# A change to a kernel

A Trainium2 kernel in raw Bass. Each change is traced through the code before it is run; then its result is given, and at the end why.

## The inputs

From the reference program:

~~~python
kernel_name = 'mk_perceiver_d1_seqx_r2_e9bed4'
~~~

The reference program's inputs, by name, type and shape:

~~~text
x: float32 [4, 128, 512]
ctx_1024: float32 [4, 2048, 512]
L0_xattn_Wq: float32 [512, 1024]
L0_xattn_bq: float32 [1024]
L0_xattn_Wk: float32 [512, 1024]
L0_xattn_bk: float32 [1024]
L0_xattn_Wv: float32 [512, 1024]
L0_xattn_bv: float32 [1024]
L0_xattn_Wo: float32 [1024, 512]
L0_xattn_bo: float32 [512]
L0_attn_head_mask: float32 [16]
L0_attn_qkv_w: float32 [1536, 512]
L0_attn_qkv_b: float32 [1536]
L0_attn_fc_w: float32 [512, 512]
L0_attn_fc_b: float32 [512]
L0_ffn_sim_matrix: float32 [512, 16]
L0_ffn_gates: float32 [16]
L0_ffn_q_proj: float32 [16, 512, 128]
L0_ffn_k_proj: float32 [16, 512, 128]
L0_ffn_v_proj: float32 [16, 512, 128]
L0_ffn_o_proj: float32 [16, 128, 512]
~~~

## The kernel

This version passes the check below. Parts that the changes do not touch are left out, as marked.

~~~python
from contextlib import ExitStack
import concourse.bass as bass
from concourse import mybir
F32 = mybir.dt.float32
F32R = mybir.dt.float32r
ALU = mybir.AluOpType
ACT = mybir.ActivationFunctionType
AX = mybir.AxisListType
P = 128
BANK = 512
EPS = 1e-5
class Shapes:
    def __init__(self, x, ctx, gates):
        self.NB, self.TQ, self.D = x.shape
        self.S = ctx.shape[1]
        self.C = self.D // P
        self.E = gates.shape[0]
        self.H, self.HD = 16, 64
        self.HW = self.H * self.HD
        self.NP = self.H // 2
# ... lines 21 to 24 left out
def make_identity(nc, pool, ident, sem):
    nc.gpsimd.memset(ident[:], 0.0).then_inc(sem, 1)
    pool.wait_ge(sem, 1)
    nc.gpsimd.affine_select(out=ident[:], in_=ident[:], compare_op=ALU.not_equal, fill=1.0, base=0,
                            pattern=[[-1, P]], channel_multiplier=1).then_inc(sem, 1)
def alias(nc, name, shape, at):
    return nc.alloc_sbuf_tensor_at(name, shape, F32, offset=at)
# ... lines 32 to 34 left out
    def __init__(self, ctx, nc, name, per, base=1):
        self.sem, self.per, self.base = ctx.enter_context(nc.semaphore(name)), per, base
class Shared:
    def __init__(self, ctx, nc, Z):
        sb = lambda name, shape, dt=F32: ctx.enter_context(nc.sbuf_tensor(name, shape, dt))
        self.ident = sb("ident", [P, P])
# ... lines 41 to 54 left out
        self.ln = [ctx.enter_context(nc.semaphore("e_" + n)) for n in LN_STEPS]
class CrossShared:
    def __init__(self, ctx, nc, Z):
        sb = lambda name, shape, dt=F32: ctx.enter_context(nc.sbuf_tensor(name, shape, dt))
# ... lines 59 to 71 left out
VB = 6
# ... lines 73 to 75 left out
def load_pair(sp, Z, M, X, wk_s, q_s, b, i):
    sp.dma_start(M.wk[:, i % 2].bitcast(F32), wk_s[i]).then_inc(X.wk_in[i % 2].sem, 16)
    for half in range(2):
        for h in range(2):
            sp.dma_start(X.q[half * Z.HD:(half + 1) * Z.HD, i % 2, h].bitcast(F32),
                         q_s[:, i, h * Z.HD:(h + 1) * Z.HD, b * P:(b + 1) * P].rearrange("l d t -> d l t")
# ... lines 82 to 84 left out
def ctx_transpose(nc, Z, M, X, ps, s, n, bank):
    for c in range(Z.C):
        mm = nc.tensor.transpose(ps[:, bank, c * P:(c + 1) * P], M.craw[:, n // 2, n % 2, c * P:(c + 1) * P], M.ident[:])
    mm.then_inc(X.ring_psum.sem, 1)
def ctx_hi(nc, Z, X, ps, s, n, bank):
    at = (4 * s + n) * P
    nc.scalar.copy(X.ctxT[:, 0, :, at:at + P], ps[:, bank].rearrange("p (c t) -> p c t", c=Z.C)).then_inc(X.chi_done.sem, 1)
def ctx_lo(nc, Z, X, ps, s, n, bank):
    at = (4 * s + n) * P
    nc.vector.tensor_tensor(X.ctxT[:, 1, :, at:at + P], ps[:, bank].rearrange("p (c t) -> p c t", c=Z.C),
                            X.ctxT[:, 0, :, at:at + P].bitcast(F32), ALU.subtract).then_inc(X.ring_out.sem, 1)
def prepare(nc, Z, M, X, x, ctx_in, Wq, bq, Wk, Wv, bo, wk_s, wv_s, q_s):
    NB, C, NP, D, HW, NC = Z.NB, Z.C, Z.NP, Z.D, Z.HW, Z.NC
    TOK = NB * P
    W = 2 * C
    XB, QB, CB = 0, 2, 4
    with ExitStack() as ctx:
        sb = lambda name, shape, dt=F32: ctx.enter_context(nc.sbuf_tensor("a_" + name, shape, dt))
        sem = lambda name: ctx.enter_context(nc.semaphore("a_" + name))
        ps = ctx.enter_context(nc.psum_tensor("a_ps", [P, 8, BANK], F32))
# ... lines 105 to 158 left out
        def _(pool):
            pool.dma_start(bqT[:], bq.rearrange("(j p) -> p j", p=P), allow_slow_non_contiguous=True).then_inc(bq_in, 16)
            pool.dma_start(bo_b[:], bo.rearrange("(a d) -> a d", a=1).broadcast_to([P, D])).then_inc(bo_in, 16)
            make_identity(nc, pool, M.ident, id_ready)
# ... lines 163 to 166 left out
            for units, _, pairs in TURNS:
# ... lines 168 to 171 left out
                for m in units:
                    n, c = divmod(m, C)
# ... lines 174 to 178 left out
        def _(pe):
            pe.wait_ge(id_ready, 2)
            for b in range(NB):
# ... lines 182 to 184 left out
                for c in range(C):
                    mm = nc.tensor.transpose(ps[:, XB + b % 2, c * P:(c + 1) * P], xn[:, b, c * P:(c + 1) * P], M.ident[:])
# ... lines 187 to 205 left out
        def weight_parts(m):
            n, c = divmod(m, C)
            if n == 0:
                return [(slice(0, HW), whi[:, m % 2], wlo[:, m % 2])]
            return [(slice(0, BANK), M.wv[:, 0, c], M.wv[:, 1, c]),
                    (slice(BANK, HW), whi[:, m % 2, :BANK], wlo[:, m % 2, :BANK])]
        @block.scalar
        def _(act):
            def store_w(m):
                n, c = divmod(m, C)
# ... lines 216 to 227 left out
            for units, chunks, pairs in TURNS + [([], [], [])]:
# ... lines 229 to 231 left out
                for j in pairs:
# ... lines 233 to 235 left out
                    nc.scalar.activation(qhi[:, j % 2], ps[:, QB + j % 2, :TOK], ACT.Identity,
                                         bias=bqT[:, j:j + 1]).then_inc(qhi_done, 1)
                for m in units:
# ... lines 239 to 241 left out
                    for cols, hi, _ in weight_parts(m):
                        ins = nc.scalar.copy(hi, w[:, m % 4, cols])
                    ins.then_inc(whi_done, 1)
# ... lines 245 to 248 left out
        def _(dve):
            layer_norm_stats(nc, dve, xs, lambda b: dve.wait_ge(x_in, 16), stats, mv, ln, NB)
            layer_norm_apply(nc, dve, xs, xn, (mv, var, std, rstd), ln, NB)
            for b in range(NB):
                dve.wait_ge(xT_psum, b + 1)
                nc.vector.tensor_copy(xnT[:, :, b * P:(b + 1) * P],
                                      ps[:, XB + b % 2].rearrange("p (c t) -> p c t", c=C)).then_inc(xT_done, 1)
            dve.wait_ge(bq_in, 16)
            for units, chunks, pairs in TURNS:
# ... lines 258 to 260 left out
                for j in pairs:
                    dve.wait_ge(qhi_done, j + 1)
                    nc.vector.scalar_tensor_tensor(qlo[:, j % 2], ps[:, QB + j % 2, :TOK], bqT[:, j:j + 1],
                                                   qhi[:, j % 2].bitcast(F32), ALU.add, ALU.subtract).then_inc(qlo_done, 1)
                for m in units:
                    dve.wait_ge(whi_done, m + 1)
                    for cols, hi, lo in weight_parts(m):
                        ins = nc.vector.tensor_tensor(lo, w[:, m % 4, cols], hi.bitcast(F32), ALU.subtract)
                    ins.then_inc(wlo_done, 1)
# ... lines 270 to 277 left out
def layer_norm_apply(nc, dve, xs, xn, tiles, sems, NB):
# ... lines 279 to 283 left out
    nc.vector.reciprocal(rstd[:], std[:]).then_inc(rstd_done, 1)
    dve.wait_ge(rstd_done, 1)
    for b in range(NB):
        nc.vector.tensor_scalar(xn[:, b], xs[:, b], mv[:, b, 0:1], rstd[:, b:b + 1],
                                ALU.subtract, ALU.mult).then_inc(xn_done, 1)
def cross_attention(nc, Z, M, X, ctx_in, bk, bv, Wo, wk_s, wv_s, q_s, late_loads):
    NB, C, NP, S, SB, NC, D, HD, HALF = Z.NB, Z.C, Z.NP, Z.S, Z.SB, Z.NC, Z.D, Z.HD, Z.HALF
    SCALE = HD ** -0.5
    STEPS = NP * SB
    LAG_SCORE, LAG_EXP, LAG_WEIGH = 1, 5, 6
    LAST = STEPS + LAG_WEIGH
    ROUNDS = 2 * SB
    KB, QB, TB, OB = 0, 2, 3, 5
# ... lines 297 to 307 left out
    ring_at = {item: at for at, item in enumerate(x for t in range(LAST + 1) for x in issued[t])}
# ... lines 309 to 311 left out
    with ExitStack() as ctx:
        sb = lambda name, shape, dt=F32: ctx.enter_context(nc.sbuf_tensor("b_" + name, shape, dt))
        ps = ctx.enter_context(nc.psum_tensor("b_ps", [P, 8, BANK], F32))
        ctxT, wk, wv, q, wo, ident = X.ctxT, M.wk, M.wv, X.q, X.wo, M.ident
        V = sb("V", [P, NC, BANK])
        kst = sb("kst", [P, 2, 2, BANK], F32R)
        prob = sb("prob", [P, 2, 2, S])
        pT = sb("pT", [P, 2, 4, P])
# ... lines 320 to 324 left out
        negm = sb("negm", [P, 2, 2])
        sums = sb("sums", [P, 2, 2, SB])
        total = sb("total", [P, 2])
        rinv = sb("rinv", [P, 2, 2])
        rb = sb("rb", [P, P])
        scaled = sb("scaled", [P, P])
        sem = lambda name, per: Count(ctx, nc, "b_" + name, per)
        k_psum = sem("k_psum", STEPS)
        qk_psum = sem("qk_psum", 2 * STEPS)
        t_psum = sem("t_psum", NP * ROUNDS)
# ... lines 335 to 337 left out
        exp_done = sem("exp_done", 2 * STEPS)
# ... lines 339 to 345 left out
        rinv_done = sem("rinv_done", NP)
# ... lines 347 to 389 left out
        def _(pe):
# ... lines 391 to 397 left out
            def project(t, first, last):
                i, s = divmod(t, SB)
# ... lines 400 to 415 left out
            def transpose_round(b, i, r):
                n = i * ROUNDS + r
                reach(pe, exp_done, b, 2 * (i * SB + r // 2) + 2)
                reach(pe, (te_done, to_done)[r % 2], b, n // 2)
                for m in range(4):
                    c, h = 2 * r + m // 2, m % 2
                    mm = nc.tensor.transpose(ps[:, TB + r % 2, m * P:(m + 1) * P],
                                             prob[:, i % 2, h, c * P:(c + 1) * P], ident[:])
                mm.then_inc(t_psum.sem, 1)
            def weigh_round(b, i, r):
# ... lines 426 to 430 left out
                for m in range(4):
                    c, h = 2 * r + m // 2, m % 2
                    col = (i % HALF * 2 + h) * HD
                    mm = nc.tensor.matmul(ps[h * HD:(h + 1) * HD, OB, 0:P], V[:, c, col:col + HD], pT[:, r % 2, m],
                                          start=c == 0, stop=c == NC - 1)
                mm.then_inc(pv_done.sem, 1)
            def spread_rinv(b, i):
                reach(pe, rinv_done, b, i + 1)
                reach(pe, pv_done, b, (i + 1) * ROUNDS)
                for h in range(2):
                    mm = nc.tensor.matmul(ps[h * HD:(h + 1) * HD, OB, P:2 * P],
                                          rinv[:, i % 2, h:h + 1].broadcast_to([P, HD]), ident[:], start=True, stop=True)
                mm.then_inc(r_psum.sem, 1)
            def ring_item(b, item):
                (kind, g, n), at = item, ring_at[item]
                bank = VB + at % 2
                reach(pe, ring_out, b, at - 1)
# ... lines 448 to 463 left out
            start(pe, k_psum, qk_psum, t_psum, pv_done, r_psum)
# ... lines 465 to 499 left out
        def _(act):
            start(act, khi_done, exp_done, te_done)
            act.wait_ge(bias_in, 32)
            with act.Fori(0, NB) as b:
                for t in range(LAST + 1):
                    w = t - LAG_WEIGH
                    if 0 <= w < STEPS:
                        n = w // SB * ROUNDS + w % SB * 2
                        reach(act, t_psum, b, n + 1)
                        reach(act, pv_done, b, n - 1)
                        nc.scalar.copy(pT[:, 0], ps[:, TB].rearrange("p (m t) -> p m t", m=4)).then_inc(te_done.sem, 1)
                    e = t - LAG_EXP
                    if 0 <= e < STEPS:
                        i, s = divmod(e, SB)
                        if s == 0:
                            reach(act, negm_done, b, i + 1)
                            reach(act, rinv_done, b, i - 1)
                        for h in range(2):
                            p = prob[:, i % 2, h, s * BANK:(s + 1) * BANK]
                            nc.scalar.activation(p, p, ACT.Exp, bias=negm[:, i % 2, h:h + 1], scale=SCALE,
                                                 accum_out=sums[:, i % 2, h, s:s + 1]).then_inc(exp_done.sem, 1)
                    if t < STEPS:
                        reach(act, k_psum, b, t + 1)
                        reach(act, qk_psum, b, 2 * (t - 1))
                        for h in range(2):
                            rows = slice(h * HD, (h + 1) * HD)
                            nc.scalar.activation(kst[rows, t % 2, h], ps[rows, KB + t % 2], ACT.Identity,
                                                 bias=bkT[rows, t // SB:t // SB + 1]).then_inc(khi_done.sem, 1)
                    for kind, g, n in issued[t]:
                        if kind == "ctx":
                            at = ctx_index(g, n)
                            reach(act, ring_psum, b, at + 1)
                            ctx_hi(nc, Z, X, ps, g, n, VB + at % 2)
        @block.vector
        def _(dve):
            start(dve, klo_done, qk_out, mt_done, negm_done, to_done, total_done, rinv_done, rb_done, o_free, attn_done)
            dve.wait_ge(bias_in, 32)
            with dve.Fori(0, NB) as b:
                for t in range(LAST + 1):
                    w = t - LAG_WEIGH
                    if w >= SB and w % SB == 0:
# ... lines 541 to 547 left out
                        nc.vector.tensor_tensor(scaled[:], ps[:, OB, 0:P], rb[:], ALU.mult).then_inc(o_free.sem, 1)
                        reach(dve, o_free, b, i + 1)
                        nc.vector.tensor_scalar(attnT[:, i], scaled[:], bvT[:, i:i + 1], None, ALU.add).then_inc(attn_done.sem, 1)
                    if 0 <= w < STEPS:
                        n = w // SB * ROUNDS + w % SB * 2 + 1
                        reach(dve, t_psum, b, n + 1)
                        reach(dve, pv_done, b, n - 1)
                        nc.vector.tensor_copy(pT[:, 1], ps[:, TB + 1].rearrange("p (m t) -> p m t", m=4)).then_inc(to_done.sem, 1)
                    if 0 <= w < STEPS and w % SB == SB - 1:
                        i = w // SB
                        reach(dve, exp_done, b, 2 * SB * (i + 1))
                        nc.vector.tensor_reduce(total[:], sums[:, i % 2], AX.X, ALU.add).then_inc(total_done.sem, 1)
                        reach(dve, total_done, b, i + 1)
                        reach(dve, r_psum, b, i - 1)
                        nc.vector.reciprocal(rinv[:, i % 2], total[:]).then_inc(rinv_done.sem, 1)
                        reach(dve, rinv_done, b, i + 1)
                    e = t - LAG_SCORE
                    if 0 <= e < STEPS:
                        i, s = divmod(e, SB)
                        for h in range(2):
                            reach(dve, qk_psum, b, 2 * e + h + 1)
                            reach(dve, t_psum, b, ROUNDS * (i - 2) + 2 * (s + 1))
                            if s == 0:
                                reach(dve, negm_done, b, i - 1)
                            nc.vector.tensor_scalar(prob[:, i % 2, h, s * BANK:(s + 1) * BANK], ps[:, QB], 1.0, None,
                                                    ALU.mult, ALU.max, accum_out=mx[:, i % 2, h, s:s + 1]).then_inc(qk_out.sem, 1)
                        if s == SB - 1:
                            reach(dve, qk_out, b, 2 * (e + 1))
                            nc.vector.tensor_reduce(mt[:], mx[:, i % 2], AX.X, ALU.max).then_inc(mt_done.sem, 1)
                            reach(dve, mt_done, b, i + 1)
                            nc.vector.tensor_scalar(negm[:, i % 2], mt[:], -SCALE, None, ALU.mult).then_inc(negm_done.sem, 1)
                            reach(dve, negm_done, b, i + 1)
                    if t < STEPS:
                        for h in range(2):
                            rows, other = slice(h * HD, (h + 1) * HD), slice((1 - h) * HD, (2 - h) * HD)
                            reach(dve, khi_done, b, 2 * t + h + 1)
                            nc.vector.scalar_tensor_tensor(kst[other, t % 2, h], ps[rows, KB + t % 2],
                                                           bkT[rows, t // SB:t // SB + 1], kst[rows, t % 2, h].bitcast(F32),
                                                           ALU.add, ALU.subtract).then_inc(klo_done.sem, 1)
                    for item in issued[t]:
                        (kind, g, n), at = item, ring_at[item]
                        bank = VB + at % 2
# ... lines 590 to 593 left out
                        reach(dve, ring_psum, b, at + 1)
# ... lines 595 to 597 left out
                        else:
                            reach(dve, ring_out, b, at)
                            rows = M.x2[:, bass.ds(b * D, D)]
                            nc.vector.tensor_tensor(rows, ps[:, bank], rows, ALU.add).then_inc(ring_out.sem, 1)
SELF_HD = 32
def load_rows(sp, Z, M, qkv_w, fc_w, part):
    G = P // SELF_HD
    for t in ((0, 1), (2,), ())[part]:
        for r in range(G):
            sp.dma_start(M.w_rows[r * SELF_HD:(r + 1) * SELF_HD, t * G:(t + 1) * G],
                         qkv_w.rearrange("(g r t d) c -> r t d g c", g=G, r=G, t=3)[r, t]).then_inc(M.rows_in[part], 16)
    if part == 2:
        sp.dma_start(M.w_rows[:, 3 * G:], fc_w.rearrange("(m p) c -> p m c", p=P)).then_inc(M.rows_in[part], 16)
def load_tile(sp, Z, M, projections, m):
    t, eg = divmod(m, 4)
    for i in range(4):
        if t < 3:
            dst = M.w_tiles[:, m % 4, i].rearrange("p (e h) -> p e h", e=4)
            src = projections[t][eg * 4:(eg + 1) * 4, i * P:(i + 1) * P].rearrange("e p h -> p e h")
        else:
            dst, src = M.w_tiles[:, m % 4, i], projections[t][eg * 4 + i]
        sp.dma_start(dst, src).then_inc(M.tile_in[m % 4], 16)
def self_attention(nc, Z, M, head_mask, qkv_b, fc_b, gates, projections):
    NB, C, D = Z.NB, Z.C, Z.D
    H, HD = 16, SELF_HD
    G = P // HD
    TILES = 4 * G
# ... lines 625 to 632 stand in the diff
        ps = ctx.enter_context(nc.psum_tensor("c_ps", [P, 8, BANK], F32))
        x2 = M.x2[:].rearrange("p (b d) -> p b d", b=NB)
        ident = M.ident
        whi, wlo = sb("whi", [P, C, 4 * D], F32R), sb("wlo", [P, C, 4 * D], F32R)
        fb_b = sb("fb_b", [P, D])
        bv_b = sb("bv_b", [P, H, HD])
        hm_b = sb("hm_b", [P, H])
        bqk = sb("bqk", [P, 2, G])
        hmT = sb("hmT", [P, 2, G])
        xn = sb("xn", [P, NB, D])
        xhi, xlo = sb("xhi", [P, C, TOK], F32R), sb("xlo", [P, C, TOK], F32R)
# ... lines 644 to 655 stand in the diff
        small_in = sem("small_in")
        ln = [sem(n) for n in LN_STEPS]
        wt_psum, whi_done, wlo_done = sem("wt_psum"), sem("whi_done"), sem("wlo_done")
        xT_psum, xhi_done, xlo_done = sem("xT_psum"), sem("xhi_done"), sem("xlo_done")
# ... lines 660 to 668 stand in the diff
        @block.sync
        def _(sp):
            for m, rows in enumerate((2 * G, 2 * G, 3 * G, 4 * G)):
                sp.wait_ge(wt_psum, rows)
                load_tile(sp, Z, M, projections, m)
        @block.gpsimd
        def _(pool):
            for r in range(G):
                rows = slice(r * HD, (r + 1) * HD)
                for t in range(2):
                    pool.dma_start(bqk[rows, t], qkv_b.rearrange("(g r t d) -> r t d g", g=G, r=G, t=3)[r, t],
                                   allow_slow_non_contiguous=True).then_inc(small_in, 16)
                pool.dma_start(hmT[rows, 1], head_mask.rearrange("(g r) -> r g", g=G)[r:r + 1].broadcast_to([HD, G]),
                               allow_slow_non_contiguous=True).then_inc(small_in, 16)
            pool.dma_start(fb_b[:], fc_b.rearrange("(a d) -> a d", a=1).broadcast_to([P, D])).then_inc(small_in, 16)
            pool.dma_start(hm_b[:], head_mask.rearrange("(a d) -> a d", a=1).broadcast_to([P, H])).then_inc(small_in, 16)
            bias = qkv_b.rearrange("(a h t d) -> a h t d", a=1, t=3, d=HD)
            pool.dma_start(bv_b[:], bias[:, :, 2].broadcast_to([P, H, HD])).then_inc(small_in, 16)
            pool.dma_start(M.gate[:, 0], gates.rearrange("(a e) -> a e", a=1).broadcast_to([P, Z.E])).then_inc(small_in, 16)
            pool.wait_ge(small_in, SMALL)
# ... lines 689 to 694 stand in the diff
                if m in (0, 2 * G, 3 * G):
                    part = max(m // G - 1, 0)
                    pe.wait_ge(M.rows_in[part], (16 * 2 * G, 16 * G, 16)[part])
                if m >= 4:
                    pe.wait_ge(wlo_done, m - 3)
                for c in range(C):
                    mm = nc.tensor.transpose(ps[:, WB + m % 4, c * P:(c + 1) * P],
                                             M.w_rows[:, ORDER[m], c * P:(c + 1) * P], ident[:])
                mm.then_inc(wt_psum, 1)
            def passes(out, a, w):
                terms = [(i, j, c) for i, j in ((0, 0), (0, 1), (1, 0)) for c in range(C)]
                for n, (i, j, c) in enumerate(terms):
                    mm = nc.tensor.matmul(out, a(i, c), w(j, c), start=n == 0, stop=n == len(terms) - 1)
                return mm
            W, XT = (whi, wlo), (xhi, xlo)
            def project_qk(j):
                g, t = divmod(j, 2)
                pe.wait_ge(wlo_done, j + 1)
                if j >= 2:
                    pe.wait_ge(qk_done, j - 1)
                tile = (t * G + g) * P
                passes(ps[:, XB + j % 2], lambda i, c: W[i][:, c, tile:tile + P], lambda i, c: XT[i][:, c]
                       ).then_inc(qk_psum, 1)
            def project_v(b):
                pe.wait_ge(wlo_done, 3 * G)
                if b >= 2:
                    pe.wait_ge(vb_done, b - 1)
# ... lines 722 to 767 stand in the diff
                weight_tile(m)
            for b in range(NB):
                pe.wait_ge(ln[5], b + 1)
                if b >= 2:
                    pe.wait_ge(xlo_done, b - 1)
                for c in range(C):
                    mm = nc.tensor.transpose(ps[:, XB + b % 2, c * P:(c + 1) * P], xn[:, b, c * P:(c + 1) * P], ident[:])
                mm.then_inc(xT_psum, 1)
            for m in range(4, 2 * G):
                weight_tile(m)
            pe.wait_ge(xlo_done, NB)
# ... lines 779 to 785 stand in the diff
                    project_v(s)
                if 0 <= s - LAG < U:
                    transpose_probs(s - LAG)
                if 0 <= s - LAG - 1 < U:
# ... lines 790 to 797 stand in the diff
            def weight_hi(m):
                act.wait_ge(wt_psum, m + 1)
                tile = ORDER[m] * P
                nc.scalar.copy(whi[:, :, tile:tile + P], ps[:, WB + m % 4].rearrange("p (c e) -> p c e", c=C)
                               ).then_inc(whi_done, 1)
            for m in range(4):
                weight_hi(m)
            act.wait_ge(ln[2], 1)
            nc.scalar.activation(std[:], var[:], ACT.Sqrt).then_inc(ln[3], 1)
            for b in range(NB):
                act.wait_ge(xT_psum, b + 1)
                nc.scalar.copy(xhi[:, :, b * P:(b + 1) * P], ps[:, XB + b % 2].rearrange("p (c t) -> p c t", c=C)
# ... lines 810 to 831 stand in the diff
        @block.vector
        def _(dve):
            def weight_lo(m):
                dve.wait_ge(whi_done, m + 1)
                tile = ORDER[m] * P
                nc.vector.tensor_tensor(wlo[:, :, tile:tile + P], ps[:, WB + m % 4].rearrange("p (c e) -> p c e", c=C),
                                        whi[:, :, tile:tile + P].bitcast(F32), ALU.subtract).then_inc(wlo_done, 1)
            def v_tile(b):
                dve.wait_ge(v_psum, b + 1)
                if b >= 2:
                    dve.wait_ge(v_done, b - 1)
                nc.vector.tensor_tensor(vb[:, b % 2], ps[:, VB + b % 2].rearrange("p (h d) -> p h d", h=H), bv_b[:],
                                        ALU.add).then_inc(vb_done, 1)
                dve.wait_ge(vb_done, b + 1)
                nc.vector.tensor_tensor(v[:, b], vb[:, b % 2], hm_b[:, :, None].broadcast_to([P, H, HD]),
                                        ALU.mult).then_inc(v_done, 1)
            layer_norm_stats(nc, dve, x2, lambda b: None, stats, mv, ln, NB)
            layer_norm_apply(nc, dve, x2, xn, (mv, var, std, rstd), ln, NB)
            for m in range(4):
                weight_lo(m)
            for b in range(NB):
                dve.wait_ge(xhi_done, b + 1)
                nc.vector.tensor_tensor(xlo[:, :, b * P:(b + 1) * P], ps[:, XB + b % 2].rearrange("p (c t) -> p c t", c=C),
                                        xhi[:, :, b * P:(b + 1) * P].bitcast(F32), ALU.subtract).then_inc(xlo_done, 1)
            for m in range(4, 2 * G):
                weight_lo(m)
            dve.wait_ge(small_in, SMALL)
            nc.vector.tensor_scalar(hmT[:, 0], hmT[:, 1], HD ** -0.5, None, ALU.mult).then_inc(hm_done, 1)
            dve.wait_ge(hm_done, 1)
            for j in range(2 * G):
                g, t = divmod(j, 2)
                dve.wait_ge(qk_psum, j + 1)
# ... lines 864 to 874 stand in the diff
                if 0 <= u < U:
# ... lines 876 to 902 stand in the diff
                    dve.wait_ge(x2_done, b + 1)
                    nc.vector.bn_stats(M.stats[:, b], x2[:, b]).then_inc(M.ln[0], 1)
                    dve.wait_ge(M.ln[0], b + 1)
                    nc.vector.bn_aggr(M.mv[:, b], M.stats[:, b]).then_inc(M.ln[1], 1)
                if s == U + 1:
                    dve.wait_ge(egate_done, 1)
                    nc.vector.tensor_scalar(M.gate[:, 2], M.gate[:, 1], 1.0, None, ALU.add).then_inc(gate_done, 1)
                    dve.wait_ge(gate_done, 1)
                    nc.vector.reciprocal(M.gate[:, 3], M.gate[:, 2]).then_inc(gate_done, 1)
def expert_attention(nc, Z, M, sim_matrix, projections, out):
    NB, C, D = Z.NB, Z.C, Z.D
    E, HD = projections[0].shape[0], projections[0].shape[2]
    EG = BANK // HD
    NG = E // EG
    TILES = 3 * NG
    ALL = 4 * NG
    TOK = NB * P
    SCALE = HD ** -0.5
    NORM_EPS = 1e-12
    NEG = -3e38
    ATTEND = 2 * NG
# ... lines 924 to 927 left out
    with ExitStack() as ctx:
        sb = lambda name, shape, dt=F32: ctx.enter_context(nc.sbuf_tensor("d_" + name, shape, dt))
        sem = lambda name: ctx.enter_context(nc.semaphore("d_" + name))
        ps = ctx.enter_context(nc.psum_tensor("d_ps", [P, 8, BANK], F32))
        x2 = M.x2[:].rearrange("p (b d) -> p b d", b=NB)
        raw, ident, ln, mv = M.w_tiles, M.ident, M.ln, M.mv
# ... lines 934 to 938 left out
        acc = sb("acc", [P, 3, NB, EG, HD])
        qkv = sb("qkv", [P, 3, NB, HD])
        qkT = sb("qkT", [P, 2, TOK])
        prob = sb("prob", [P, NB, P])
        probT = sb("probT", [P, NB, P])
        aohi, aolo = sb("aohi", [P, NB, P], F32R), sb("aolo", [P, NB, P], F32R)
# ... lines 945 to 957 left out
        mx, nmx, sums, rinv = sb("mx", [P, NB]), sb("nmx", [P, NB]), sb("sums", [P, NB]), sb("rinv", [P, NB])
# ... lines 959 to 965 left out
        square_done, norm_done, gsub_done = sem("square_done"), sem("norm_done"), sem("gsub_done")
        y_psum, y_used = sem("y_psum"), sem("y_used")
        qkv_done, qkT_psum, qkT_done = sem("qkv_done"), sem("qkT_psum"), sem("qkT_done")
        s_psum, max_done, exp_done, prob_done = sem("s_psum"), sem("max_done"), sem("exp_done"), sem("prob_done")
        pT_psum, pT_done, ao_psum = sem("pT_psum"), sem("pT_done"), sem("ao_psum")
        aohi_done, aolo_done = sem("aohi_done"), sem("aolo_done")
# ... lines 972 to 983 left out
        def _(pool):
# ... lines 985 to 992 left out
            for m in range(TILES + 1, ALL):
                pool.wait_ge(whi_done, m + 1)
                nc.gpsimd.tensor_tensor(wlo[:, m % 2], raw[:, m % 4], whi[:, m % 2].bitcast(F32), ALU.subtract
                                        ).then_inc(wlo_done, 1)
        @block.tensor
        def _(pe):
            def product(m, b):
# ... lines 1000 to 1002 left out
                elif YB + n == SIMB:
                    pe.wait_ge(norm_done, 1)
# ... lines 1005 to 1015 left out
            def gate_logits():
# ... lines 1017 to 1024 left out
            def transpose_qk():
                for t in range(2):
                    pe.wait_ge(qkv_done, t + 1)
                    for b in range(NB):
                        mm = nc.tensor.transpose(ps[:, t, b * P:(b + 1) * P], qkv[:, t, b], ident[:])
                    mm.then_inc(qkT_psum, 1)
            def scores():
                pe.wait_ge(qkT_done, 2)
                for b in range(NB):
                    mm = nc.tensor.matmul(ps[:, SB_, b * P:(b + 1) * P], qkT[:, 0, b * P:(b + 1) * P],
                                          qkT[:, 1, b * P:(b + 1) * P], start=True, stop=True)
                mm.then_inc(s_psum, 1)
            def transpose_probs():
                for b in range(NB):
                    pe.wait_ge(prob_done, b + 1)
                    mm = nc.tensor.transpose(ps[:, PTB, b * P:(b + 1) * P], prob[:, b], ident[:])
# ... lines 1041 to 1043 left out
                pe.wait_ge(qkv_done, 2 + b + 1)
                nc.tensor.matmul(ps[:, HB[b], :P], qkv[:, 2, b], probT[:, b], start=True, stop=True).then_inc(ao_psum, 1)
            def output(n):
                m, b, e = OUTS[n]
                pe.wait_ge(*(y_used, (TILES * NB + n - 3) * EG) if n < 4 else (o_used, n - 3))
                if e == 0:
                    pe.wait_ge(wlo_done, m + 1)
                pe.wait_ge(aolo_done, b + 1)
                terms = ((aohi, whi), (aolo, whi), (aohi, wlo))
                for i, (aa, ww) in enumerate(terms):
                    mm = nc.tensor.matmul(ps[:, YB + n % 4], aa[:, b], ww[:, m % 2, e], start=i == 0, stop=i == 2)
                mm.then_inc(o_psum, 1)
            for b in range(NB):
                pe.wait_ge(ln[5], b + 1)
                for c in range(C):
                    mm = nc.tensor.transpose(ps[:, HB[b], c * P:(c + 1) * P], xn[:, b, c * P:(c + 1) * P], ident[:])
                mm.then_inc(hT_psum, 1)
            pe.wait_ge(const_done, 4)
            pe.wait_ge(sq_done, 1)
# ... lines 1063 to 1069 stand in the diff
                    if (m, b) in after:
                        after[m, b]()
                    if m == TILES - 1 and b >= 1:
                        attend(b - 1)
            for n in range(len(OUTS)):
                output(n)
                if n == 1:
                    attend(NB - 1)
        @block.scalar
        def _(act):
            def weight_hi(m):
                act.wait_ge(M.tile_in[m % 4], 16 * 4 * (m // 4 + 1))
                if m >= TILES + 2:
                    act.wait_ge(o_psum, (m - 1 - TILES) * EG * NB)
                elif m >= 2:
                    act.wait_ge(y_psum, (m - 1) * NB)
                nc.scalar.copy(whi[:, m % 2], raw[:, m % 4]).then_inc(whi_done, 1)
            act.wait_ge(ln[2], 1)
            nc.scalar.activation(std[:], var[:], ACT.Sqrt).then_inc(ln[3], 1)
            weight_hi(0)
            act.wait_ge(small_in, 16)
            nc.scalar.copy(sm_split[:, :, :E], sm[:]).then_inc(smhi_done, 1)
            for b in range(NB):
                act.wait_ge(hT_psum, b + 1)
                nc.scalar.copy(hhi[:, :, b * P:(b + 1) * P], ps[:, HB[b]].rearrange("p (c t) -> p c t", c=C)
                               ).then_inc(hhi_done, 1)
            for b in range(NB):
                if b >= 1:
                    act.wait_ge(square_done, b)
                nc.scalar.activation(junk[:], xn[:, b], ACT.Square, accum_out=norm[:, 0, b:b + 1]).then_inc(square_done, 1)
            act.wait_ge(norm_done, 2)
# ... lines 1101 to 1103 left out
            nc.scalar.activation(g[:, 11], g[:, 10], ACT.Exp).then_inc(gexp_done, 1)
            for m in range(2, ALL):
                if m == ATTEND + 3:
                    for b in range(NB):
                        act.wait_ge(max_done, b + 1)
                        nc.scalar.activation(prob[:, b], prob[:, b], ACT.Exp, bias=nmx[:, b:b + 1], scale=SCALE,
                                             accum_out=sums[:, b:b + 1]).then_inc(exp_done, 1)
                if m == TILES:
                    act.wait_ge(pT_psum, 1)
                    nc.scalar.copy(probT[:], ps[:, PTB].rearrange("p (b t) -> p b t", b=NB)).then_inc(pT_done, 1)
                if m == TILES + 1:
                    for b in range(NB):
                        act.wait_ge(ao_psum, b + 1)
                        nc.scalar.copy(aohi[:, b], ps[:, HB[b], :P]).then_inc(aohi_done, 1)
                weight_hi(m)
        @block.vector
        def _(dve):
            V = nc.vector
            count = [0]
            def step(ins):
                count[0] += 1
                ins.then_inc(chain, 1)
                dve.wait_ge(chain, count[0])
            def weight_lo(m):
                dve.wait_ge(whi_done, m + 1)
                V.tensor_tensor(wlo[:, m % 2], raw[:, m % 4], whi[:, m % 2].bitcast(F32), ALU.subtract).then_inc(wlo_done, 1)
            def tokens_lo(b):
                dve.wait_ge(hhi_done, b + 1)
                V.tensor_tensor(hlo[:, :, b * P:(b + 1) * P], ps[:, HB[b]].rearrange("p (c t) -> p c t", c=C),
                                hhi[:, :, b * P:(b + 1) * P].bitcast(F32), ALU.subtract).then_inc(hlo_done, 1)
            layer_norm_apply(nc, dve, x2, xn, (mv, var, std, rstd), ln, NB)
            dve.wait_ge(small_in, 16)
            V.tensor_tensor(sq[:], sm[:], sm[:], ALU.mult).then_inc(sq_done, 1)
# ... lines 1137 to 1139 left out
            V.tensor_tensor(sm_split[:, :, E:], sm[:], sm_split[:, :, :E].bitcast(F32), ALU.subtract).then_inc(smlo_done, 1)
# ... lines 1141 to 1143 left out
            V.tensor_scalar(norm[:, 1, NB:], ps[:, SIMB, :E], NORM_EPS, None, ALU.add).then_inc(norm_done, 1)
            dve.wait_ge(square_done, NB)
            V.tensor_scalar(norm[:, 1, :NB], norm[:, 0, :NB], NORM_EPS, None, ALU.add).then_inc(norm_done, 1)
            dve.wait_ge(root_done, 1)
            step(V.reciprocal(norm[:, 3], norm[:, 2]))
            dve.wait_ge(gate_psum, 1)
            step(V.tensor_reduce(lgs[:], ps[:, GATEB, :NB * 2 * E].rearrange("p (b i e) -> p b e i", b=NB, i=2), AX.X, ALU.add))
            for b in range(NB):
                ins = V.scalar_tensor_tensor(lg0[:, b], lgs[:, b], norm[:, 3, b:b + 1],
                                             norm[:, 3, NB:], ALU.mult, ALU.mult)
            step(ins)
            step(V.tensor_tensor(lg[:], lg0[:], M.gate[:, 3, None, :].broadcast_to([P, NB, E]), ALU.subtract))
            wide = lambda a: a[:, :, None].broadcast_to([P, NB, E])
            revb = rev[:, None, :].broadcast_to([P, NB, E])
            dve.wait_ge(const_done, 4)
            left, top = lg[:], []
            for k in range(2):
                o = 3 * k
                step(V.tensor_reduce(g1[:, 2 * k], left, AX.X, ALU.max))
                step(V.tensor_tensor(g[:, o], left, wide(g1[:, 2 * k]), ALU.is_equal))
                step(V.tensor_tensor(g[:, o + 1], g[:, o], revb, ALU.mult))
                step(V.tensor_reduce(g1[:, 2 * k + 1], g[:, o + 1], AX.X, ALU.max))
                step(V.tensor_tensor(g[:, o + 2], revb, wide(g1[:, 2 * k + 1]), ALU.is_equal))
                top.append(g[:, o + 2])
                if k == 0:
                    step(V.scalar_tensor_tensor(g[:, 6], g[:, 2], -16.0, lg[:], ALU.mult, ALU.add))
# ... lines 1170 to 1173 left out
            step(V.tensor_tensor(g[:, 9], g[:, 7], wide(g1[:, 4]), ALU.mult))
            step(V.tensor_tensor(g[:, 13], g[:, 8], g[:, 9], ALU.add))
            step(V.tensor_scalar(g[:, 12], lg[:], 0.0, None, ALU.max))
            step(V.tensor_reduce(g1[:, 5], g[:, 12], AX.X, ALU.max))
            V.tensor_tensor(g[:, 10], g[:, 12], wide(g1[:, 5]), ALU.subtract).then_inc(gsub_done, 1)
            weight_lo(1)
            dve.wait_ge(gexp_done, 1)
            step(V.tensor_tensor(g[:, 14], g[:, 11], g[:, 13], ALU.mult))
            step(V.tensor_reduce(g1[:, 6], g[:, 14], AX.X, ALU.add))
            step(V.reciprocal(g1[:, 7], g1[:, 6]))
            step(V.tensor_tensor(rw[:], g[:, 14], wide(g1[:, 7]), ALU.mult))
            def use_product(m, b):
                t, eg = divmod(m, NG)
# ... lines 1187 to 1190 left out
                for j in range(EG):
                    e = eg * EG + j
                    y, w = ps[:, YB + n % 4, j * HD:(j + 1) * HD], rw[:, b, e:e + 1]
                    if eg == 0:
                        ins = V.tensor_scalar(acc[:, t, b, j], y, w, None, ALU.mult)
                    else:
                        ins = V.scalar_tensor_tensor(acc[:, t, b, j], y, w, acc[:, t, b, j], ALU.mult, ALU.add)
                    ins.then_inc(y_used, 1)
            def attention_lo(b):
                dve.wait_ge(aohi_done, b + 1)
                V.tensor_tensor(aolo[:, b], ps[:, HB[b], :P], aohi[:, b].bitcast(F32), ALU.subtract).then_inc(aolo_done, 1)
            def copy_qkT():
                for t in range(2):
                    dve.wait_ge(qkT_psum, t + 1)
                    V.tensor_copy(qkT[:, t], ps[:, t]).then_inc(qkT_done, 1)
            def score_maxima():
                dve.wait_ge(s_psum, 1)
                step(V.tensor_tensor(prob[:], ps[:, SB_].rearrange("p (b t) -> p b t", b=NB),
                                     cmask[:, None, :].broadcast_to([P, NB, P]), ALU.add))
                step(V.tensor_reduce(mx[:], prob[:], AX.X, ALU.max))
                V.tensor_scalar(nmx[:], mx[:], -SCALE, None, ALU.mult).then_inc(max_done, NB)
            def normalise():
                dve.wait_ge(exp_done, NB)
                step(V.reciprocal(rinv[:], sums[:]))
                for b in range(NB):
                    V.tensor_scalar(prob[:, b], prob[:, b], rinv[:, b:b + 1], None, ALU.mult).then_inc(prob_done, 1)
            after = {(ATTEND, 2): copy_qkT, (ATTEND + 1, 0): score_maxima, (ATTEND + 1, 3): normalise}
            for m in range(TILES):
                t, eg = divmod(m, NG)
                for b in range(NB):
                    use_product(m, b)
                    if (m, b) in after:
                        after[m, b]()
                    if m == TILES - 1:
                        dve.wait_ge(y_used, EG * (m * NB + b + 1))
                        V.tensor_reduce(qkv[:, t, b], acc[:, t, b].rearrange("p j h -> p h j"), AX.X, ALU.add
# ... lines 1227 to 1231 left out
                if eg == NG - 1 and t < 2:
                    dve.wait_ge(y_used, EG * NB * (m + 1))
                    V.tensor_reduce(qkv[:, t], acc[:, t].rearrange("p b j h -> p b h j"), AX.X, ALU.add).then_inc(qkv_done, 1)
            for n, (m, b, e) in enumerate(OUTS):
# ... lines 1236 to 1240 left out
                V.scalar_tensor_tensor(x2[:, b], ps[:, YB + n % 4], rw[:, b, w:w + 1], x2[:, b],
                                       ALU.mult, ALU.add).then_inc(o_used, 1)
# ... lines 1243 to 1248 left out
def perceiver_layer(nc, x, ctx_1024, Wq, bq, Wk, bk, Wv, bv, Wo, bo, head_mask, qkv_w, qkv_b, fc_w, fc_b,
# ... lines 1250 to 1256 left out
    with ExitStack() as ctx:
        M = Shared(ctx, nc, Z)
        with ExitStack() as inner:
            X = CrossShared(inner, nc, Z)
# ... lines 1261 to 1279 left out
~~~

## The check

Each version is built for the chip and then run in the instruction-level simulator with its race detector on. The run must end, and the outputs must be finite and agree with the reference within bounds. A version can fail by a data race, a semaphore race, a deadlock, NaN or inf, wrong values, a read of memory that it has not written, or a refusal by the build. The simulator fills memory that was never written with NaN and refuses most reads of bytes that still belong to an earlier tile.

## Change 1, to the kernel above

~~~diff
--- before.py
+++ after.py
@@ -625,8 +625,9 @@
     ORDER = [t * G + g for g in range(G) for t in range(2)] + list(range(2 * G, TILES))
     TOK = NB * P
     U = NB * G
-    LAG = 3
-    WB, XB, LB, PB, AB, VB, TB, FB = 0, 4, 0, 2, 4, 6, 6, 7
+    LAG = 4
+    BUFS = 6
+    WB, XB, LB, PB, AB, VB, FB = 0, 4, 0, 2, 4, 6, 7
     with ExitStack() as ctx:
         sb = lambda name, shape, dt=F32: ctx.enter_context(nc.sbuf_tensor("c_" + name, shape, dt))
         sem = lambda name: ctx.enter_context(nc.semaphore("c_" + name))
@@ -644,12 +645,11 @@
         qkT = sb("qkT", [P, 2, G, TOK])
         v = sb("v", [P, NB, H, HD])
         vb = sb("vb", [P, 2, H, HD])
-        prob = sb("prob", [P, 4, G, P])
+        prob = sb("prob", [P, BUFS, G, P])
         negm = sb("negm", [P, U, G])
-        sums = sb("sums", [P, NB, G, G])
-        rinv = sb("rinv", [P, NB, H])
+        sums = sb("sums", [P, U, G])
+        rinv = sb("rinv", [P, U, G])
         pT = sb("pT", [P, 2, G, P])
-        ao = sb("ao", [P, 2, H, HD])
         aohi, aolo = sb("aohi", [P, 2, C, P], F32R), sb("aolo", [P, 2, C, P], F32R)
         stats, mv = sb("stats", [P, NB, 6]), sb("mv", [P, NB, 2])
         var, std, rstd = sb("var", [P, NB]), sb("std", [P, NB]), sb("rstd", [P, NB])
@@ -660,9 +660,10 @@
         hm_done, qk_psum, qk_done = sem("hm_done"), sem("qk_psum"), sem("qk_done")
         egate_done, gate_done = sem("egate_done"), sem("gate_done")
         v_psum, vb_done, v_done = sem("v_psum"), sem("vb_done"), sem("v_done")
-        l_psum, max_done, exp_done, rinv_done = sem("l_psum"), sem("max_done"), sem("exp_done"), sem("rinv_done")
+        l_psum, max_done, exp_done = sem("l_psum"), sem("max_done"), sem("exp_done")
+        rinv_done, norm_done = sem("rinv_done"), sem("norm_done")
         t_psum, t_done, pv_psum = sem("t_psum"), sem("t_done"), sem("pv_psum")
-        ao_done, aoT_psum, aohi_done, aolo_done = sem("ao_done"), sem("aoT_psum"), sem("aohi_done"), sem("aolo_done")
+        aohi_done, aolo_done = sem("aohi_done"), sem("aolo_done")
         fc_psum, x1b_done, x2_done = sem("fc_psum"), sem("x1b_done"), sem("x2_done")
         block = ctx.enter_context(nc.Block())
         SMALL = 16 * (4 + 3 * G)
@@ -689,6 +690,10 @@
             for b in range(NB):
                 pool.wait_ge(ln[5], b + 1)
                 nc.gpsimd.tensor_tensor(x2[:, b], x2[:, b], fb_b[:], ALU.add).then_inc(x1b_done, 1)
+            for u in range(U):
+                pool.wait_ge(rinv_done, u + 1)
+                p = prob[:, u % BUFS]
+                nc.gpsimd.tensor_tensor(p, p, rinv[:, u, :, None].broadcast_to([P, G, P]), ALU.mult).then_inc(norm_done, 1)
         @block.tensor
         def _(pe):
             def weight_tile(m):
@@ -722,46 +727,38 @@
                 passes(ps[:, VB + b % 2], lambda i, c: XT[i][:, c, b * P:(b + 1) * P],
                        lambda i, c: W[i][:, c, 2 * D:3 * D]).then_inc(v_psum, 1)
             def logits(u):
-                b, r = divmod(u, G)
-                rows = slice(r * HD, (r + 1) * HD)
+                b, g = divmod(u, G)
                 if u == 0:
                     pe.wait_ge(qk_done, 2 * G)
                     pe.wait_ge(wlo_done, TILES)
                 if u >= 2:
                     pe.wait_ge(exp_done, u - 1)
-                for g in range(G):
-                    mm = nc.tensor.matmul(ps[:, LB + u % 2, g * P:(g + 1) * P], qkT[rows, 0, g, b * P:(b + 1) * P],
+                for r in range(G):
+                    rows = slice(r * HD, (r + 1) * HD)
+                    mm = nc.tensor.matmul(ps[:, LB + u % 2, r * P:(r + 1) * P], qkT[rows, 0, g, b * P:(b + 1) * P],
                                           qkT[rows, 1, g, b * P:(b + 1) * P], start=True, stop=True)
                 mm.then_inc(l_psum, 1)
             def transpose_probs(u):
-                pe.wait_ge(exp_done, u + 1)
+                pe.wait_ge(norm_done, u + 1)
                 if u >= 2:
                     pe.wait_ge(t_done, u - 1)
-                for g in range(G):
-                    mm = nc.tensor.transpose(ps[:, PB + u % 2, g * P:(g + 1) * P], prob[:, u % 4, g], ident[:])
+                for r in range(G):
+                    mm = nc.tensor.transpose(ps[:, PB + u % 2, r * P:(r + 1) * P], prob[:, u % BUFS, r], ident[:])
                 mm.then_inc(t_psum, 1)
             def weigh(u):
-                b, r = divmod(u, G)
+                b, g = divmod(u, G)
                 pe.wait_ge(t_done, u + 1)
-                if r == 0:
+                if g == 0:
                     pe.wait_ge(v_done, b + 1)
-                    if b >= 1:
-                        pe.wait_ge(ao_done, b)
-                for g in range(G):
-                    h = G * g + r
-                    mm = nc.tensor.matmul(ps[:, AB, h * HD:(h + 1) * HD], pT[:, u % 2, g], v[:, b, h], start=True, stop=True)
+                    if b >= 2:
+                        pe.wait_ge(aolo_done, b - 1)
+                for r in range(G):
+                    mm = nc.tensor.matmul(ps[r * HD:(r + 1) * HD, AB + b % 2, g * P:(g + 1) * P], v[:, b, G * g + r],
+                                          pT[:, u % 2, r], start=True, stop=True)
                 mm.then_inc(pv_psum, 1)
-            def transpose_out(b):
-                pe.wait_ge(ao_done, b + 1)
-                pe.wait_ge(*(aolo_done, b) if b >= 1 else (vb_done, NB))
-                for c in range(C):
-                    mm = nc.tensor.transpose(ps[:, TB, c * P:(c + 1) * P],
-                                             ao[:, b % 2].rearrange("p h d -> p (h d)")[:, c * P:(c + 1) * P], ident[:])
-                mm.then_inc(aoT_psum, 1)
             def out_product(b):
                 pe.wait_ge(aolo_done, b + 1)
-                if b >= 1:
-                    pe.wait_ge(x2_done, b)
+                pe.wait_ge(*(x2_done, b) if b >= 1 else (vb_done, NB))
                 A = (aohi, aolo)
                 passes(ps[:, FB], lambda i, c: A[i][:, b % 2, c], lambda i, c: W[i][:, c, 3 * D:]).then_inc(fc_psum, 1)
             for m in range(4):
@@ -779,7 +776,7 @@
             for j in range(2 * G):
                 project_qk(j)
                 weight_tile(2 * G + j)
-            for s in range(U + LAG + 3):
+            for s in range(U + LAG + 2):
                 if s < U:
                     logits(s)
                 if s < NB:
@@ -790,8 +787,6 @@
                     weigh(s - LAG - 1)
                 b, at = divmod(s - LAG - 1 - G, G)
                 if 0 <= b < NB and at == 0:
-                    transpose_out(b)
-                if 0 <= b < NB and at == 1:
                     out_product(b)
         @block.scalar
         def _(act):
@@ -810,22 +805,22 @@
                                ).then_inc(xhi_done, 1)
             for m in range(4, TILES):
                 weight_hi(m)
-            for s in range(U + LAG + 3):
+            for s in range(U + LAG + 2):
                 if s < U:
-                    b, r = divmod(s, G)
                     act.wait_ge(max_done, s + 1)
-                    if s >= 4:
-                        act.wait_ge(t_psum, s - 3)
-                    for g in range(G):
-                        ins = nc.scalar.activation(prob[:, s % 4, g], ps[:, LB + s % 2, g * P:(g + 1) * P], ACT.Exp,
-                                                   bias=negm[:, s, g:g + 1], accum_out=sums[:, b, g, r:r + 1])
+                    if s >= BUFS:
+                        act.wait_ge(t_psum, s - BUFS + 1)
+                    for r in range(G):
+                        ins = nc.scalar.activation(prob[:, s % BUFS, r], ps[:, LB + s % 2, r * P:(r + 1) * P], ACT.Exp,
+                                                   bias=negm[:, s, r:r + 1], accum_out=sums[:, s, r:r + 1])
                     ins.then_inc(exp_done, 1)
-                b, at = divmod(s - LAG - 1 - G, G)
-                if 0 <= b < NB and at == 0:
-                    act.wait_ge(aoT_psum, b + 1)
+                u = s - LAG - 1
+                if 0 <= u < U and u % G == G - 1:
+                    b = u // G
+                    act.wait_ge(pv_psum, u + 1)
                     if b >= 2:
                         act.wait_ge(fc_psum, b - 1)
-                    nc.scalar.copy(aohi[:, b % 2], ps[:, TB].rearrange("p (c q) -> p c q", c=C)).then_inc(aohi_done, 1)
+                    nc.scalar.copy(aohi[:, b % 2], ps[:, AB + b % 2].rearrange("p (c q) -> p c q", c=C)).then_inc(aohi_done, 1)
                 if s == U:
                     act.wait_ge(small_in, SMALL)
                     nc.scalar.activation(M.gate[:, 1], M.gate[:, 0], ACT.Exp, scale=-1.0).then_inc(egate_done, 1)
@@ -864,11 +859,14 @@
                 nc.vector.tensor_scalar(qkT[:, t, g], ps[:, XB + j % 2], bqk[:, t, g:g + 1], hmT[:, t, g:g + 1],
                                         ALU.add, ALU.mult).then_inc(qk_done, 1)
                 weight_lo(2 * G + j)
-            for s in range(U + LAG + 3):
+            for s in range(U + LAG + 2):
                 if s < U:
                     dve.wait_ge(l_psum, s + 1)
-                    nc.vector.tensor_reduce(negm[:, s], ps[:, LB + s % 2].rearrange("p (g k) -> p g k", g=G), AX.X, ALU.max,
+                    nc.vector.tensor_reduce(negm[:, s], ps[:, LB + s % 2].rearrange("p (r k) -> p r k", r=G), AX.X, ALU.max,
                                             negate=True).then_inc(max_done, 1)
+                if 1 <= s <= U:
+                    dve.wait_ge(exp_done, s)
+                    nc.vector.reciprocal(rinv[:, s - 1], sums[:, s - 1]).then_inc(rinv_done, 1)
                 if s < NB:
                     v_tile(s)
                 u = s - LAG
@@ -876,27 +874,16 @@
                     dve.wait_ge(t_psum, u + 1)
                     if u >= 2:
                         dve.wait_ge(pv_psum, u - 1)
-                    nc.vector.tensor_copy(pT[:, u % 2], ps[:, PB + u % 2].rearrange("p (g q) -> p g q", g=G)
+                    nc.vector.tensor_copy(pT[:, u % 2], ps[:, PB + u % 2].rearrange("p (r q) -> p r q", r=G)
                                           ).then_inc(t_done, 1)
-                    if u % G == G - 1:
-                        b = u // G
-                        dve.wait_ge(exp_done, u + 1)
-                        nc.vector.reciprocal(rinv[:, b], sums[:, b].rearrange("p g r -> p (g r)")).then_inc(rinv_done, 1)
                 u = s - LAG - 1
                 if 0 <= u < U and u % G == G - 1:
                     b = u // G
-                    dve.wait_ge(pv_psum, u + 1)
-                    dve.wait_ge(rinv_done, b + 1)
-                    if b >= 2:
-                        dve.wait_ge(aoT_psum, b - 1)
-                    nc.vector.tensor_tensor(ao[:, b % 2], ps[:, AB].rearrange("p (h d) -> p h d", h=H),
-                                            rinv[:, b, :, None].broadcast_to([P, H, HD]), ALU.mult).then_inc(ao_done, 1)
+                    dve.wait_ge(aohi_done, b + 1)
+                    nc.vector.tensor_tensor(aolo[:, b % 2], ps[:, AB + b % 2].rearrange("p (c q) -> p c q", c=C),
+                                            aohi[:, b % 2].bitcast(F32), ALU.subtract).then_inc(aolo_done, 1)
                 b, at = divmod(s - LAG - 1 - G, G)
                 if 0 <= b < NB and at == 0:
-                    dve.wait_ge(aohi_done, b + 1)
-                    nc.vector.tensor_tensor(aolo[:, b % 2], ps[:, TB].rearrange("p (c q) -> p c q", c=C),
-                                            aohi[:, b % 2].bitcast(F32), ALU.subtract).then_inc(aolo_done, 1)
-                if 0 <= b < NB and at == 1:
                     dve.wait_ge(fc_psum, b + 1)
                     dve.wait_ge(x1b_done, b + 1)
                     nc.vector.tensor_tensor(x2[:, b], ps[:, FB], x2[:, b], ALU.add).then_inc(x2_done, 1)
@@ -1063,7 +1050,7 @@
             for c in range(C):
                 mm = nc.tensor.matmul(ps[:, SIMB, :E], ones[:], sq[:, c], start=c == 0, stop=c == C - 1)
             mm.then_inc(sim_psum, 1)
-            after = {(0, 1): gate_logits, (ATTEND, 1): transpose_qk, (ATTEND, 3): scores, (ATTEND + 2, 1): transpose_probs}
+            after = {(0, 0): gate_logits, (ATTEND, 1): transpose_qk, (ATTEND, 3): scores, (ATTEND + 2, 1): transpose_probs}
             for m in range(TILES):
                 for b in range(NB):
                     product(m, b)
~~~

### Trace

1. Hunks in order.
 - Constants: LAG 3→4, BUFS=6; TB dropped; AB=4 now spans banks 4 and 5; FB stays 7.
 - Tiles: prob 4→6 slots; sums and rinv become [P,U,G]; ao removed.
 - Semaphores: norm_done added; ao_done and aoT_psum removed.
 - Pool: new loop scaling prob in place by rinv.
 - PE: logits, transpose_probs and weigh take b, g from u and loop over r; weigh writes the transposed output; transpose_out removed; out_product takes the vb_done wait. The loop is U+LAG+2.
 - ACT: exp over r, slot u%6; aohi copied from AB+b%2.
 - DVE: reciprocal per unit, aolo from AB+b%2, out-product add one step earlier.
 - Expert part: gate_logits after (0,0) instead of (0,1).

2. Sizes. D = C·128 with BANK-wide tiles gives C=4, and `after` keys with b=3 fit NB=4. With G=4, U=16. prob grows by 2·4·128·4 = 4096 B per partition and ao gave back 2·16·32·4 = 4096 B. sums and rinv stay at 64 floats. Net growth is zero.

3. Loop ends. The trips are s=0..21. logits(15) is at s=15, the last reciprocal (unit 15) at s=16, transpose_probs(15) at s=19, weigh(15) at s=20. out_product(b) needs s-9 = 4b, so b=0 at 9 and b=3 at 21. Every unit is served.

4. Does the prob chain close? ACT exp(s) writes slot s%6 and, for s≥6, waits `t_psum, s - BUFS + 1`; at s=6 that is 1, so unit 0 has been transposed. DVE reciprocal waits `exp_done, s` and reads sums[:, s-1]. Pool waits `rinv_done, u + 1`, which follows that exp, and increments norm_done. PE waits `norm_done, u + 1`. Slot reuse therefore comes after both the scaling and the transpose. Pool reads and writes SBUF only, each partition its own, so the core-to-core warning for Pool is not met.

5. Layout. sums[:, u, r] is per query row and head r of group g, and rinv broadcasts over k: correct normalisation. weigh outputs partitions r·32..r·32+31, columns g·128..: feature G·g·32 + r·32 + d = 128g + 32r + d, which is chunk c=g, as aohi's `(c q)` view and `W[i][:, c, 3D:]` need. The stationary v[:, b, 4g+r] is [128,32] and the moving pT[:, u%2, r] is [128,128], giving [32,128]. Correct.

6. Can the single-matmul start flags in weigh damage earlier columns? Each matmul has start and stop true. The flag clears bits over the bank × quadrant, not data, and no group accumulates later. Values stand.

7. AB reuse. Banks 4 and 5 held XB; weigh(0) issues after logits(0), which waited `qk_done, 2 * G`. weigh for b=2 waits aolo_done ≥ 1, i.e. aolo(0); that followed `aohi_done`, so both readers of bank 4 are finished. ACT's copy waits pv_psum 4(b+1), and DVE reads after aohi_done, so the two never read that bank at once.

8. Removed waits. `ao_done` guarded AB; aolo_done now does. `aoT_psum` guarded TB and ao, both gone. TB's `vb_done, NB` moved to out_product(0), which writes bank 7, last used by VB for b=1 and 3. FB reuse keeps x2_done b. aohi[b%2] reuse waits fc_psum b-1, and aolo follows aohi_done, so it inherits that order.

9. Deadlock? At s=4 PE issues logits(4) needing exp_done 3, then transpose_probs(0) needing norm_done 1, from DVE's step 1 reciprocal and Pool. At s=13 weigh(8) needs aolo_done 1, made at DVE step 8 from ACT step 8, which needs pv_psum 4 from PE step 8. At s=21 out_product(3) needs aolo_done 4 from DVE step 20 and x2_done 3 from DVE step 17. Pool's first loop needs ln[5], given before. No cycle appears.

10. logits itself. Before, unit u had one `rows` slice: all four matmuls sat in row tile 32r and wrote bank LB+u%2. The next unit, with another r, wrote the other bank, and u+2 waited on exp_done. Now `for r in range(G): rows = slice(r * HD, (r + 1) * HD)` writes `ps[:, LB + u % 2, r * P:(r + 1) * P]`. Operands start at partitions 0, 32, 64, 96 with K=32, so the four matmuls lie in four row tiles, and all write one bank on all 128 partitions, at disjoint columns.

11. Does queue order serialise them? The Trainium skill's TensorE page says small-K matmuls in distinct row groups run concurrently, starting about 4 ns apart, though ending in program order. Its PSUM page says different row tiles may not access one bank at the same time, that software must synchronise them, and that two such writes of one tiling mode into one bank × quadrant raise a collision; disjoint columns give no exemption. In-order completion does not keep 128-column streams apart. Only the last matmul carries an increment and no wait sits between r=0 and r=1. Nothing closes this; it occurs from unit 0 on.

12. Compare weigh: its K is 128, and r moves the output partition, so these are column tiles in disjoint quadrants, which may share a bank. transpose_probs contracts over all 128 partitions. Neither has the hazard.

13. gate_logits one product earlier: its body and product's waits are largely left out, so nothing is decided there. The printed DVE lines make smlo_done and norm_done without needing product(0,1).

14. Weighing. Semaphores, layout, space and slots all close. The one open fault is the row-tile writes into one PSUM bank in logits(0), which no wait orders. Whether the detector models TensorE against itself is not printed, so a clean run stays possible. The forecast is a PSUM bank conflict, met at the first unit's logits.

Verdict before the run: it fails with a data race (chance of passing: 45 in 100).

### Result

The version failed with a data race.

~~~text
PsumBankConflict: PSUM bank conflict (core 0): PE WRITE(c_ps) and the earlier PE WRITE(c_ps) both use PSUM bank 0, partitions 0-31, and nothing orders them: the earlier instruction is PE instruction #6273 and engine PE is only synchronized with PE instructions through #6272. PSUM collision: two Tensor Engine matmuls from different row tiles (stationary operands at SBUF partitions 0 and 32, tiling mode 32x128) write the same PSUM bank quadrant (partitions 0-127 and 0-127) without ordering. The PE array runs different row tiles of one tiling mode concurrently; on trn2 this is NRT error 1004 (PSUM_COLLISION) at 4 or more fp32 columns per matmul and silently wrong sums at 1-2 columns.
Prior Instruction I-5153 :  PE Matmult wait:S[c_wlo_done]>=16 out=[dt.float32@c_ps_set:[[4096, 128], [1, 128]]] in=[dt.float32@c_qkT_set+2048:[[4096, 32], [1, 128]], dt.float32@c_qkT_set:[[4096, 32], [1, 128]]] start_tensor_calc=True stop_tensor_calc=True tile_size=(32, 128) tile_position=(0, 0) 
Current Instruction I-5154 :  PE Matmult out=[dt.float32@c_ps_set+128:[[4096, 128], [1, 128]]] in=[dt.float32@c_qkT_set+133120:[[4096, 32], [1, 128]], dt.float32@c_qkT_set+131072:[[4096, 32], [1, 128]]] start_tensor_calc=True stop_tensor_calc=True tile_size=(32, 128) tile_position=(32, 0) 
~~~

## Trying a fix

Steps 10 and 11 found it: I-5153 and I-5154 are the r=0 and r=1 matmuls of `logits(0)`, row tiles 0 and 32, both writing bank 0. One row tile per unit is needed; the printed banks cannot double-buffer four row tiles, so `logits` and `weigh` must regroup together.

~~~diff
--- before.py
+++ after.py
@@ -728,5 +728,6 @@
                        lambda i, c: W[i][:, c, 2 * D:3 * D]).then_inc(v_psum, 1)
             def logits(u):
-                b, g = divmod(u, G)
+                b, r = divmod(u, G)
+                rows = slice(r * HD, (r + 1) * HD)
                 if u == 0:
                     pe.wait_ge(qk_done, 2 * G)
@@ -734,7 +735,6 @@
                 if u >= 2:
                     pe.wait_ge(exp_done, u - 1)
-                for r in range(G):
-                    rows = slice(r * HD, (r + 1) * HD)
-                    mm = nc.tensor.matmul(ps[:, LB + u % 2, r * P:(r + 1) * P], qkT[rows, 0, g, b * P:(b + 1) * P],
+                for g in range(G):
+                    mm = nc.tensor.matmul(ps[:, LB + u % 2, g * P:(g + 1) * P], qkT[rows, 0, g, b * P:(b + 1) * P],
                                           qkT[rows, 1, g, b * P:(b + 1) * P], start=True, stop=True)
                 mm.then_inc(l_psum, 1)
@@ -747,13 +747,13 @@
                 mm.then_inc(t_psum, 1)
             def weigh(u):
-                b, g = divmod(u, G)
+                b, r = divmod(u, G)
                 pe.wait_ge(t_done, u + 1)
-                if g == 0:
+                if r == 0:
                     pe.wait_ge(v_done, b + 1)
                     if b >= 2:
                         pe.wait_ge(aolo_done, b - 1)
-                for r in range(G):
+                for g in range(G):
                     mm = nc.tensor.matmul(ps[r * HD:(r + 1) * HD, AB + b % 2, g * P:(g + 1) * P], v[:, b, G * g + r],
-                                          pT[:, u % 2, r], start=True, stop=True)
+                                          pT[:, u % 2, g], start=True, stop=True)
                 mm.then_inc(pv_psum, 1)
             def out_product(b):
~~~

Each unit now holds one r: its four matmuls share a row tile, the next unit uses the other bank, and `exp_done` guards unit u+2. Softmax, scaling and transposes treat the unit's second index as a plain slot, so only `weigh` must agree; four units still fill all 16 blocks of AB. Counts and space stay unchanged. The main risk is the earlier `gate_logits`, whose body and waits are left out. Chance of passing: 85 in 100.

The patched version passed the check.

The run confirms that one r per unit cures the conflict, with the other hunks, `gate_logits` at (0, 0) included; none was tested alone, and nothing ran on a chip. Given up are a group's four heads in one unit and `weigh`'s four column tiles within a unit. "One row tile per unit is needed" is too strong: a wait between matmuls of different row tiles would also order them.

## Why change 1 failed

The rule that decides the case is on the Trainium skill's PSUM page: different row tiles of one tiling mode must not write one bank × quadrant at once, and software has to order them. Before the change, `rows` fixed outside the loop over `g`, the alternating bank `LB + u % 2` and `pe.wait_ge(exp_done, u - 1)` together protected these lines.

A chip would be harmed: at 128 columns per matmul the skill reports error 1004, measured on trn2. This kernel was not run there.

The trace in hindsight. Steps 10 and 11 decided it, and they hold. Step 1's "out-product add one step earlier" holds only relative to LAG: with LAG raised by one, the add for block b stays at s = 4b + 9. Step 1 also says that `transpose_probs` takes b, g from u; it takes neither, and only its loop, its slot and its wait change.

These numbers of the trace, recounted, agree: 22 trips, `out_product(3)` at s=21, 4096 B gained and 4096 B returned, aolo(0) at s=8.

Step 14 left open whether the detector checks TensorE against itself; the first result settles that it does. Step 12's clearing of `weigh` fits the patched version, where successive units still write different column tiles of one bank. Step 13 left `gate_logits` undecided; the patched version keeps it at (0, 0) and passes, so the check finds no fault in that move there.

To carry over. When small-K matmuls vary their operand start partition while writing one PSUM bank × quadrant, check the row tile of each: different row tiles of one tiling mode need different banks or quadrants, or a wait or an explicit drain between them, since TensorE queue order is not enough.
